# A change to a kernel

A Trainium2 kernel in raw Bass. Each change is traced through the code before it is run; then its result is given, and at the end why.

## The inputs

The reference program's inputs, by name, type and shape:

~~~text
x: float32 [64, 256, 256]
adj: float32 [256, 256]
L0_gnn_W1: float32 [256, 512]
L0_gnn_W2: float32 [512, 1024]
L0_gnn_W3: float32 [1024, 256]
L1_gnn_W1: float32 [256, 128]
L1_gnn_b1: float32 [128]
L1_gnn_W2: float32 [128, 256]
L1_gnn_b2: float32 [256]
~~~

## The kernel

This version passes the check below. Parts that the changes do not touch are left out, as marked.

~~~python
from contextlib import ExitStack
import concourse.bass as bass
from concourse import mybir
F32 = mybir.dt.float32
ALU = mybir.AluOpType
ACT = mybir.ActivationFunctionType
AX = mybir.AxisListType
P = 128
N = 256
NB = N // P
LAST = N - 2
C0 = 16
KS = 20
ROUNDS = 2
REFINE = 2
ROUNDS_OF = 16
TWO_WAY = P // ROUNDS_OF
LN_EPS = 1e-5
HOUSE = 20
CONSTS = 15
TREE = 7
JOINS = 2 * TREE + 5
SLOTS2 = 8
LEVELS = 4
NEAR = 1e-12
DEFLATE = 0.45 * 8 * 2.0 ** -24 / 2 ** 0.5
def gnn_spectral_kernel(nc, x, adj, g_w1, g_w2, g_w3, s_w1, s_b1, s_w2, s_b2, out):
    B = x.shape[0]
    F = x.shape[2]
    H1 = g_w1.shape[1]
    H2 = g_w2.shape[1]
    HS = s_w1.shape[1]
# ... lines 33 to 35 left out
    x1_dram = nc.dram_tensor("x1_dram", (B, N, F), F32, kind="Internal").ap()
    x1rows = x1_dram.rearrange("n (b p) f -> n p b f", p=P)
    with ExitStack() as ctx:
        def sb(name, shape):
            return ctx.enter_context(nc.sbuf_tensor(name, shape, F32))
        def pb(name, shape):
            return ctx.enter_context(nc.psum_tensor(name, shape, F32))
        def sem(name):
            return ctx.enter_context(nc.semaphore(name))
# ... lines 45 to 67 left out
        A = sb("A", [P, NB, N])
        tmp = sb("tmp", [P, NB, N])
        QT = sb("QT", [P, NB, N])
        V = sb("V", [P, NB, N])
# ... lines 72 to 105 left out
        Y = before_y[:, :].rearrange("p (n b) -> p n b", b=NB)
# ... lines 107 to 110 left out
        VT = shared[:, TREE * N + TREE * P:12 * N].rearrange("p (a n) -> p a n", a=3)
# ... lines 112 to 119 left out
        Z = sb("Z", [P, NB, N])
# ... lines 121 to 125 left out
        T = sb("T", [P, NB, N])
        R = sb("R", [P, NB, N])
        E = sb("E", [P, NB, N])
# ... lines 129 to 132 left out
        U = sb("U", [P, NB, N])
        UT = sb("UT", [P, NB, N])
        xl = sb("xl", [P, 2, NB, F])
        xres = sb("xr", [P, 2, NB, F])
        xin = sb("xin", [P, SLOTS2, NB, F])
        h = sb("h", [P, 2, NB, F])
        h2 = sb("h2", [P, 4, NB, F])
        stat = sb("stat", [P, 2, 6, NB])
        aggT = sb("aggT", [P, 2, FB, N])
# ... lines 142 to 145 left out
        res = sb("res", [P, 2, NB, F])
        bn = sb("bn", [P, 2, NB, 6])
        mv = sb("mv", [P, 2, NB, 2])
        rs = sb("rs", [P, 2, 4, NB])
        h2T = sb("h2T", [P, 2, FB, N])
        proj = sb("proj", [P, 2, NB, HS])
# ... lines 152 to 161 left out
        load_xl = [sem(f"load_xl{i}") for i in range(2)]
        load_xr = [sem(f"load_xr{i}") for i in range(2)]
        load_x1 = [sem(f"load_x1_{i}") for i in range(SLOTS2)]
        consts, transposed, deg_ready, deg_root = sem("consts"), sem("transposed"), sem("deg_ready"), sem("deg_root")
        dis_ready, dis_rows, qt_init, setup_v = sem("dis_ready"), sem("dis_rows"), sem("qt_init"), sem("setup_v")
# ... lines 167 to 177 left out
        gram, tz_ready, e_ready, ze_ready = sem("gram"), sem("tz_ready"), sem("e_ready"), sem("ze_ready")
        w_ready, ln2_p, bias_rows = sem("w_ready"), sem("ln2_p"), sem("bias_rows")
        unit, evac, x1_ready, x1_saved = sem("unit"), sem("evac"), sem("x1_ready"), sem("x1_saved")
        ln2_v, h2_ready = sem("ln2_v"), sem("h2_ready")
        turned, turned_saved, projected, proj_saved = (
            sem("turned"), sem("turned_saved"), sem("projected"), sem("proj_saved"))
        spectral, spec_saved, back, back_saved = sem("spectral"), sem("spec_saved"), sem("back"), sem("back_saved")
        s_out, fin_ready, shifted, stored = sem("s_out"), sem("fin_ready"), sem("shifted"), sem("stored")
        LN_AT = (1, 5)
        FROM_ONE = (v_saved, house_v, sturm_v, vec_v, evac, x1_ready, fin_ready)
        primer = sb("primer", [P, len(FROM_ONE)])
        block = ctx.enter_context(nc.Block())
        def blocks(k0):
            return range(1 if k0 + 1 >= P else 0, NB)
        def columns(k0):
            return max(k0, P) if k0 + 1 >= P else k0
        GROUPS = [(0, 3, 10, 0.64), (3, 7, 11, 0.64), (7, 10, 12, 0.64), (10, 11, 12, 0.64), (11, 12, 13, 0.64),
                  (12, 19, 13, 0.62), (19, 21, 14, 0.62)]
        WITH_STEPS = GROUPS[-1][1]
        FIRST_STEP = [sum((b - a) * n for a, b, n, _ in GROUPS[:g]) for g in range(len(GROUPS))]
        TAIL = range(FIRST_STEP[-1] + (GROUPS[-1][1] - GROUPS[-1][0]) * GROUPS[-1][2], LAST)
        PAIRS = B // 2
        REFINE_AT, REFINE_EVERY, TURN_AT, VECTORS_AT = 14, 4, 56, 60
        FIRST_ROUND = WITH_STEPS + 2
        UNITS = [(s, j, q) for s, parts in
                 (("agg", 1), ("hid", NB), ("agg2", H1B // 2), ("hid2", H2B // 2), ("g3", 1), ("res", 1))
                 for j in range(2) for q in range(parts)]
        NU = len(UNITS)
        AT = {n: i for i, n in enumerate(UNITS)}
        SIZE = {"agg": 4, "hid": 4, "agg2": 4, "hid2": 8, "g3": 16, "res": 4}
        PARTS = {"agg": 1, "hid": 1, "agg2": 1, "hid2": 2, "g3": 4, "res": 1}
        FRAGS = [(i, p, PARTS[st]) for i, (st, _, _) in enumerate(UNITS) for p in range(PARTS[st])]
        WORK = [(i, m, SIZE[st] // (2 if st == "hid" else SIZE[st])) for i, (st, _, _) in enumerate(UNITS)
                for m in range(2 if st == "hid" else SIZE[st])]
        def beside(steps, share):
            filled = [([], []) for _ in range(steps)]
            total, done = sum(size for _, _, size in WORK), 0
            for i, m, size in WORK:
                step, place = divmod(done * steps / total, 1)
                filled[int(step)][int(place >= share)].append((i, m))
                done += size
            return filled
        REFLECTORS_AT = 10
        def completed(slot):
            return [i for i, m in slot if m == (2 if UNITS[i][0] == "hid" else SIZE[UNITS[i][0]]) - 1]
        @block.sync
        def _(sp):
# ... lines 225 to 229 left out
            sp.dma_start(c2[:, :], s_b2.rearrange("(o n) -> o n", o=1).to_broadcast([P, F])).then_inc(load_w, 16)
            def load(dst, sems, pair):
                for j in range(2):
                    sp.dma_start(dst[:, j, :, :], xrows[bass.ds(2 * pair + j, 1), :, :, :]
                                 .rearrange("o p b f -> p (o b) f")).then_inc(sems[j], 16)
            def save_pair(pair):
                sp.wait_ge(x1_ready, 2 * pair + 3)
                for j in range(2):
                    sp.dma_start(x1rows[bass.ds(2 * pair + j, 1), :, :, :].rearrange("o p b f -> p (o b) f"),
                                 xres[:, j, :, :]).then_inc(x1_saved, 16)
                sp.wait_ge(x1_saved, 32 * pair + 32)
            load(xl, load_xl, 0)
            load(xres, load_xr, 0)
            sp.wait_ge(h_ready, 2)
            load(xl, load_xl, 1)
            with sp.Fori(0, PAIRS - 2) as t:
                sp.wait_ge(h_ready, 2 * t + 4)
                load(xl, load_xl, t + 2)
                save_pair(t)
                load(xres, load_xr, t + 1)
            save_pair(PAIRS - 2)
            load(xres, load_xr, PAIRS - 1)
            def load_one(b, slot):
                sp.dma_start(xin[:, slot, :, :], x1rows[bass.ds(b, 1), :, :, :]
                             .rearrange("o p b f -> p (o b) f")).then_inc(load_x1[slot], 16)
            def store_one(b, slot):
                sp.wait_ge(fin_ready, b + 2)
                sp.dma_start(outrows[bass.ds(b, 1), :, :, :].rearrange("o p b f -> p (o b) f"),
                             xin[:, slot, :, :]).then_inc(stored, 16)
                sp.wait_ge(stored, 16 * b + 16)
            for b in range(SLOTS2):
                load_one(b, b)
            save_pair(PAIRS - 1)
            with sp.Fori(0, B // SLOTS2 - 1) as t:
                for s in range(SLOTS2):
                    store_one(SLOTS2 * t + s, s)
                    load_one(SLOTS2 * (t + 1) + s, s)
            for s in range(SLOTS2):
                store_one(B - SLOTS2 + s, s)
        @block.gpsimd
        def _(pool):
            pool.memset(ones[:, :], 1.0).then_inc(consts, 1)
            pool.memset(below[:, :, :], 1.0).then_inc(consts, 1)
            pool.memset(ident[:, :, :], 0.0).then_inc(consts, 1)
            pool.memset(mhalf[:, :], -0.5).then_inc(consts, 1)
            pool.memset(Eb[:, :], 0.0).then_inc(consts, 1)
            pool.memset(V[:, :, :], 0.0).then_inc(consts, 1)
            for i, value in enumerate((-1.0 / F, 1.0 / F, LN_EPS, -1.0)):
                pool.memset(coef[:, i, :], value).then_inc(consts, 1)
            for i, first in enumerate(FROM_ONE):
# ... lines 280 to 285 left out
            pool.iota(cut[:, :], pattern=[[1, KS]], base=1, channel_multiplier=0,
                      allow_small_or_imprecise_dtypes=True).then_inc(consts, 1)
            pool.iota(cut0[:, :], pattern=[[1, C0]], base=1, channel_multiplier=C0,
                      allow_small_or_imprecise_dtypes=True).then_inc(consts, 1)
            pool.iota(index[:, :], pattern=[[P, NB]], base=0, channel_multiplier=1,
                      allow_small_or_imprecise_dtypes=True).then_inc(consts, 1)
            pool.wait_ge(consts, CONSTS)
            def keep_reflector(k, b0):
                pool.wait_ge(v_ready, k + 1)
                pool.tensor_copy(Eb[:, bass.ds(k, 1)], sc[:, 4:5])
                pool.tensor_copy(V[:, b0:NB, bass.ds(k, 1)].squeeze(2), v[:, b0:NB]).then_inc(v_saved, 1)
            def ln_minus_mean(pair, j):
                st = stat[:, j, :, :]
                n = 2 * pair + j
                pool.wait_ge(ln_sum, n + 1)
                pool.tensor_tensor(st[:, 1, :], st[:, 0, :], coef[:, 0, :], ALU.mult).then_inc(ln_mean, 1)
            def ln_scale(pair, j):
                st = stat[:, j, :, :]
                n = 2 * pair + j
                pool.wait_ge(ln_sq, n + 1)
                pool.tensor_tensor(st[:, 3, :], st[:, 2, :], coef[:, 1, :], ALU.mult).then_inc(ln_p, 1)
                pool.wait_ge(ln_p, 4 * n + 1)
                pool.tensor_tensor(st[:, 3, :], st[:, 3, :], coef[:, 2, :], ALU.add).then_inc(ln_p, 1)
                pool.wait_ge(ln_p, 4 * n + 2)
                pool.tensor_tensor(st[:, 4, :], st[:, 3, :], mhalf[:, :], ALU.pow).then_inc(ln_p, 1)
                pool.wait_ge(ln_p, 4 * n + 3)
                pool.tensor_tensor(st[:, 5, :], st[:, 1, :], st[:, 4, :], ALU.mult).then_inc(ln_p, 1)
            def add_x(pair, j):
                pool.wait_ge(load_xr[j], 16 * pair + 16)
                pool.wait_ge(evac, NU * pair + AT["res", j, 0] + 2)
                pool.tensor_tensor(xres[:, j, :, :], xres[:, j, :, :], res[:, j, :, :], ALU.add).then_inc(x1_ready, 1)
            for j in range(2):
                ln_minus_mean(0, j)
                ln_scale(0, j)
            for (first, last, steps, share), k0 in zip(GROUPS, FIRST_STEP):
                with pool.Fori(first, last) as t:
                    for s in range(steps):
                        keep_reflector(steps * t + (k0 - steps * first) + s, blocks(k0)[0])
# ... lines 324 to 327 left out
                    for j in range(2):
                        add_x(t, j)
            for k in TAIL:
                keep_reflector(k, NB - 1)
# ... lines 332 to 338 left out
                                   pattern=[[-2 * half, P // (2 * half)], [0, half]],
                                   channel_multiplier=1).then_inc(halved, 1)
                pool.wait_ge(halved, 2 * l + 2)
                pool.affine_select(out=first_halves, in_=first_halves, compare_op=ALU.is_ge, fill=0.0,
                                   base=2 * half - 1, pattern=[[2 * half, P // (2 * half)], [0, half]],
                                   channel_multiplier=-1).then_inc(halved, 1)
            pool.wait_ge(halved, 2 * TREE + 1)
            pool.wait_ge(gram_saved, 1)
            for l in range(TREE):
                pool.tensor_tensor(crossed[:, l, :, :], gramV[:, :, :],
                                   halves[:, l, :].unsqueeze(1).to_broadcast([P, 2, P]), ALU.mult).then_inc(crossed_s, 1)
            with pool.Fori(WITH_STEPS, PAIRS - 1) as t:
                for j in range(2):
                    ln_minus_mean(t + 1, j)
                    ln_scale(t + 1, j)
                for j in range(2):
                    add_x(t, j)
            for j in range(2):
                add_x(PAIRS - 1, j)
            def ln2_scalars(pair, s):
                b = 2 * pair + s
                pool.wait_ge(ln2_v, 4 * NB * pair + 4 * NB)
                pool.tensor_tensor(rs[:, s, 0, :], mv[:, s, :, 1], coef[:, 2, :], ALU.add).then_inc(ln2_p, 1)
                pool.wait_ge(ln2_p, 4 * b + 1)
                pool.tensor_tensor(rs[:, s, 1, :], rs[:, s, 0, :], mhalf[:, :], ALU.pow).then_inc(ln2_p, 1)
                pool.wait_ge(ln2_p, 4 * b + 2)
                pool.tensor_tensor(rs[:, s, 2, :], mv[:, s, :, 0], rs[:, s, 1, :], ALU.mult).then_inc(ln2_p, 1)
                pool.wait_ge(ln2_p, 4 * b + 3)
                pool.tensor_tensor(rs[:, s, 3, :], rs[:, s, 2, :], coef[:, 3, :], ALU.mult).then_inc(ln2_p, 1)
            with pool.Fori(0, PAIRS) as t:
                for s in range(2):
                    ln2_scalars(t, s)
        @block.scalar
        def _(act):
            act.wait_ge(deg_ready, 1)
            act.activation(small[:, 3, :], small[:, 2, :], ACT.Sqrt).then_inc(deg_root, 1)
            def step_root(k, c0):
                act.wait_ge(house_v, HOUSE * k + 2)
                act.activation(squares[:, c0:N], xr[:, c0:N], ACT.Square, accum_out=root_s[:, 0:1]).then_inc(sq, 1)
                act.wait_ge(sq, k + 1)
                act.activation(root_s[:, 1:2], root_s[:, 0:1], ACT.Sqrt, bias=tiny[:, 0:1]).then_inc(root, 1)
            def ln_sums(pair, j):
                act.wait_ge(load_xl[j], 16 * pair + 16)
                for b in range(NB):
                    ins = act.activation(h[:, j, b, :], xl[:, j, b, :], ACT.Copy, accum_out=stat[:, j, 0, b:b + 1])
                ins.then_inc(ln_sum, 1)
            def ln_squares(pair, j):
                act.wait_ge(ln_mean, 2 * pair + j + 1)
                for b in range(NB):
                    ins = act.activation(h[:, j, b, :], xl[:, j, b, :], ACT.Square,
                                         bias=stat[:, j, 1, b:b + 1], accum_out=stat[:, j, 2, b:b + 1])
                ins.then_inc(ln_sq, 1)
            def ln_apply(pair, j):
                act.wait_ge(ln_p, 4 * (2 * pair + j) + 4)
                for b in range(NB):
                    ins = act.activation(h[:, j, b, :], xl[:, j, b, :], ACT.Relu,
                                         bias=stat[:, j, 5, b:b + 1], scale=stat[:, j, 4, b:b + 1])
                ins.then_inc(h_ready, 1)
            LN = (ln_sums, ln_squares, ln_apply)
            def evacuate(pair, i):
                stage, j, q = UNITS[i]
                dst = {"agg": lambda: aggT[:, j, :, :], "hid": lambda: hid[:, j, q:q + 1, :],
                       "agg2": lambda: agg2T[:, j, 2 * q:2 * q + 2, :],
                       "hid2": lambda: hid2T[:, j, 2 * q:2 * q + 2, :],
                       "g3": lambda: g3[:, j, :, :], "res": lambda: res[:, j, :, :]}[stage]()
                act.wait_ge(unit, NU * pair + i + 1)
                if stage == "res":
                    act.wait_ge(x1_ready, 2 * pair + j + 1)
                act.activation(dst.rearrange("p a n -> p (a n)"), ring[i % 4][:, :],
                               ACT.Relu if stage in ("hid", "hid2") else ACT.Copy).then_inc(evac, 1)
            for j in range(2):
                for part in LN:
                    part(0, j)
            for (first, last, steps, share), k0 in zip(GROUPS, FIRST_STEP):
                work_beside = beside(steps, share)
                with act.Fori(first, last) as t:
                    for s in range(steps):
                        k = steps * t + (k0 - steps * first) + s
# ... lines 417 to 419 left out
                        for j, at in enumerate(LN_AT):
                            if 0 <= s - at < 6 and (s - at) % 2 == 0:
                                LN[(s - at) // 2](t + 1, j)
                        for i in completed(work_beside[s][0]):
# ... lines 424 to 432 left out
            def save_join(n):
                act.wait_ge(t_made, n + 1)
                if n < 2 * TREE and n % 2 == 0:
                    ins = act.activation(Gn[:, :, :].rearrange("p a n -> p (a n)"), ps[0][:, 0:2 * P],
                                         ACT.Copy, scale=-1.0)
                elif n < 2 * TREE:
                    ins = act.activation(Tt[:, :, :, :].rearrange("p o a n -> p (o a n)"), ps[1][:, :], ACT.Copy)
                elif n == 2 * TREE:
                    ins = act.activation(Rn[:, :], ps[0][:, 0:N], ACT.Copy, scale=-1.0)
                elif n == 2 * TREE + 1:
                    ins = act.activation(QT[:, :, :].rearrange("p a n -> p (a n)"), ps[1][:, :], ACT.Copy)
                elif n == 2 * TREE + 2:
                    ins = act.activation(M2[:, :], ps[0][:, 0:N], ACT.Copy)
                elif n == 2 * TREE + 3:
                    ins = act.activation(Xn[:, :], ps[0][:, N:2 * N], ACT.Copy, scale=-1.0)
                else:
                    ins = act.activation(QT[:, 1, :], ps[1][:, 0:N], ACT.Copy)
                ins.then_inc(t_saved, 1)
            def pair_body(pair, more, joins=False):
                for f, (i, part, parts) in enumerate(FRAGS):
                    if joins and 0 <= f - REFLECTORS_AT < JOINS:
                        save_join(f - REFLECTORS_AT)
                    if part < parts - 1:
                        continue
                    evacuate(pair, i)
                    for j in range(2):
                        if more and AT["hid2", j, 0] <= i < AT["hid2", j, 0] + len(LN):
                            LN[i - AT["hid2", j, 0]](pair + 1, j)
            with act.Fori(WITH_STEPS, FIRST_ROUND) as t:
                pair_body(t, True)
            pair_body(FIRST_ROUND, True, True)
            with act.Fori(FIRST_ROUND + 1, PAIRS - 2) as t:
                pair_body(t, True)
            act.wait_ge(z_root_in, 1)
            act.activation(nrm[:, 1, :], nrm[:, 0, :], ACT.Sqrt).then_inc(z_root, 1)
            pair_body(PAIRS - 2, True)
            pair_body(PAIRS - 1, False)
            def normalise(pair, slot):
                for j in range(2):
                    act.wait_ge(ln2_p, 4 * (2 * pair + j) + 4)
                    for r in range(NB):
                        ins = act.activation(h2[:, (slot + j) % 4, r, :], xin[:, slot + j, r, :], ACT.Relu,
                                             bias=rs[:, j, 3, r:r + 1], scale=rs[:, j, 1, r:r + 1])
                    ins.then_inc(h2_ready, 1)
            def save_turned(pair):
                for j in range(2):
                    act.wait_ge(turned, 2 * pair + j + 1)
                    act.activation(h2T[:, j, :, :].rearrange("p a n -> p (a n)"), p2[j][0][:, :],
                                   ACT.Copy).then_inc(turned_saved, 1)
            def save_back(pair):
                for j in range(2):
                    act.wait_ge(back, 2 * pair + j + 1)
                    act.activation(backT[:, j, :], p2[j][2][:, 0:N], ACT.Copy).then_inc(back_saved, 1)
            def second(pair, q, more):
                if more > 0:
                    save_turned(pair + 1)
                save_back(pair)
                if more > 1:
                    normalise(pair + 2, 2 * ((q + 2) % (SLOTS2 // 2)))
            normalise(0, 0)
            normalise(1, 2)
            save_turned(0)
            with act.Fori(0, B // SLOTS2 - 1) as t:
                for q in range(SLOTS2 // 2):
                    second(SLOTS2 // 2 * t + q, q, 2)
            for q in range(SLOTS2 // 2):
                second(PAIRS - SLOTS2 // 2 + q, q, SLOTS2 // 2 - 1 - q)
        @block.vector
        def _(dve):
            count = [0]
            def link(ins):
                count[0] += 1
                ins.then_inc(setup_v, 1)
                dve.wait_ge(setup_v, count[0])
            def flat(t):
                return t[:, :, :].rearrange("p b n -> p (b n)")
            link(dve.memset(tiny[:, :], 1e-30))
            dve.wait_ge(transposed, 1)
            dve.wait_ge(load_adj, 16)
# ... lines 512 to 541 left out
                def done(i):
                    dve.wait_ge(house_v, HOUSE * k + i + 1)
                def at(ins):
                    ins.then_inc(house_v, 1)
# ... lines 546 to 607 left out
            for (first, last, steps, share), k0 in zip(GROUPS, FIRST_STEP):
                with dve.Fori(first, last) as t:
                    for s in range(steps):
                        householder(steps * t + (k0 - steps * first) + s, k0, blocks(k0))
# ... lines 612 to 642 left out
                def at(ins):
                    ins.then_inc(sturm_v, 1)
                    sturm[0] += 1
                    return sturm[0]
                def minus_points(g):
                    i, n = ROUNDS_OF * g, ROUNDS_OF if g < TWO_WAY else 1
                    for d, diag in ((0, Db[:, i:i + n]), (1, Db[:, N - n - i:N - i][:, ::-1])):
                        ins = dve.tensor_tensor(piv[g % 2][:, 0:n, d, :],
                                                diag.unsqueeze(2).to_broadcast([P, n, W]),
                                                pts.unsqueeze(1).to_broadcast([P, n, W]), ALU.subtract)
                        made = at(ins)
                    return made
# ... lines 655 to 742 left out
            RF, QF = Rfb[:, 0:N - 1, :], Qfb[:, 1:N, :]
# ... lines 744 to 826 left out
                link(dve.tensor_tensor(t1, Z[:, :, m - 1:N:size], Eabs[:, m - 1:N:size].unsqueeze(1)
                                       .to_broadcast([P, NB, nodes]), ALU.mult))
                link(dve.tensor_tensor(t2, Z[:, :, m:N:size], Eb[:, m - 1:N:size].unsqueeze(1)
                                       .to_broadcast([P, NB, nodes]), ALU.mult))
                link(dve.tensor_tensor(t1, t1, t2, ALU.add))
                link(dve.tensor_tensor(t1, t1, mass, ALU.mult))
                link(dve.tensor_reduce(sgn[:, 1, :], t1, AX.X, ALU.add))
                link(dve.tensor_scalar(sgn[:, 2, :], sgn[:, 1, :], 0.0, 2.0, ALU.is_lt, ALU.mult))
                link(dve.tensor_scalar(sgn[:, 2, :], sgn[:, 2, :], -1.0, None, ALU.add))
                link(dve.tensor_tensor(sgn[:, 0, :], sgn[:, 1, :], sgn[:, 2, :], ALU.mult))
                link(dve.tensor_scalar(sgn[:, 0, :], sgn[:, 0, :], -1.0, thr[:, 0:1], ALU.mult, ALU.is_gt))
                link(dve.tensor_tensor(sgn[:, 2, :], sgn[:, 2, :], sgn[:, 3, :], ALU.subtract))
                link(dve.tensor_tensor(sgn[:, 2, :], sgn[:, 2, :], sgn[:, 0, :], ALU.mult))
                link(dve.tensor_tensor(sgn[:, 3, :], sgn[:, 3, :], sgn[:, 2, :], ALU.add))
            for b in range(NB):
                ins = dve.tensor_scalar(Z[:, b, :], Z[:, b, :], sgn[:, 3, b:b + 1], None, ALU.mult)
            ins.then_inc(z_ready, 1)
            dve.wait_ge(z_turned, 2)
            dve.tensor_copy(flat(Zt), ps[0][:, :]).then_inc(zt_ready, 1)
            dve.wait_ge(u_made, 1)
            dve.tensor_copy(flat(U), ps[1][:, :]).then_inc(u_saved, 1)
            dve.tensor_copy(flat(UT), ps[2][:, :]).then_inc(u_saved, 1)
            dve.wait_ge(bias_rows, 1)
            dve.wait_ge(u_saved, 2)
            link(dve.tensor_tensor(c2[:, :], c2[:, :], ps[3][:, N:2 * N], ALU.add))
            link(dve.tensor_scalar(floor, ps[3][:, 0:HS], -1.0, None, ALU.mult))
            link(dve.tensor_reduce(usum[:, :], U[:, :, :], AX.X, ALU.add))
            for b in range(NB):
                link(dve.tensor_scalar(shift[:, b, :], c2[:, :], usum[:, b:b + 1], None, ALU.mult))
            def statistics(j, slot, turn):
                dve.wait_ge(load_x1[slot], 16 * turn + 16)
                for r in range(NB):
                    dve.bn_stats(bn[:, j, r, :], xin[:, slot, r, :]).then_inc(ln2_v, 1)
            def aggregate(j):
                for r in range(NB):
                    dve.bn_aggr(mv[:, j, r, :], bn[:, j, r, :]).then_inc(ln2_v, 1)
            def save_proj(pair, j):
                dve.wait_ge(projected, 2 * pair + j + 1)
                dve.tensor_copy(proj[:, j, :, :].rearrange("p a d -> p (a d)"),
                                p2[j][1][:, 0:NB * HS]).then_inc(proj_saved, 1)
            def save_spec(pair, j):
                dve.wait_ge(spectral, 2 * pair + j + 1)
                dve.tensor_tensor(spec[:, j, :, :],
                                  p2[j][1][:, NB * HS:2 * NB * HS].rearrange("p (a d) -> p a d", a=NB),
                                  floor.unsqueeze(1).to_broadcast([P, NB, HS]), ALU.max).then_inc(spec_saved, 1)
            def add_shift(j, slot):
                dve.tensor_tensor(xin[:, slot, :, :], xin[:, slot, :, :], shift[:, :, :], ALU.add).then_inc(shifted, 1)
            def add_x1(pair, j, slot):
                dve.wait_ge(s_out, 2 * pair + j + 1)
                dve.wait_ge(shifted, 2 * pair + j + 1)
                dve.tensor_tensor(xin[:, slot, :, :], p2[j][3][:, :].rearrange("p (a n) -> p a n", a=NB),
                                  xin[:, slot, :, :], ALU.add).then_inc(fin_ready, 1)
            def body(pair, q, more, turn):
                for j in range(2):
                    save_proj(pair, j)
                for j in range(2):
                    save_spec(pair, j)
                if more:
                    after = (q + 2) % (SLOTS2 // 2)
                    dve.wait_ge(ln2_v, 4 * NB * (pair + 2))
                    for j in range(2):
                        statistics(j, 2 * after + j, turn + (q + 2) // (SLOTS2 // 2))
                    dve.wait_ge(ln2_v, 4 * NB * (pair + 2) + 2 * NB)
                    dve.wait_ge(h2_ready, 2 * pair + 4)
                else:
                    dve.wait_ge(h2_ready, 2 * pair + 2)
                add_shift(0, 2 * q)
                if more:
                    for j in range(2):
                        aggregate(j)
                add_shift(1, 2 * q + 1)
                for j in range(2):
                    add_x1(pair, j, 2 * q + j)
            for pair in range(2):
                if pair > 0:
                    dve.wait_ge(ln2_v, 4 * NB * pair)
                    dve.wait_ge(h2_ready, 2 * pair)
                for j in range(2):
                    statistics(j, 2 * pair + j, 0)
                dve.wait_ge(ln2_v, 4 * NB * pair + 2 * NB)
                for j in range(2):
                    aggregate(j)
            with dve.Fori(0, B // SLOTS2 - 1) as t:
                for q in range(SLOTS2 // 2):
                    body(SLOTS2 // 2 * t + q, q, True, t)
            for q in range(SLOTS2 // 2):
                body(PAIRS - SLOTS2 // 2 + q, q, q < SLOTS2 // 2 - 2, B // SLOTS2 - 1)
        @block.tensor
        def _(pe):
            pe.wait_ge(consts, CONSTS)
            pe.wait_ge(load_adj, 16)
            for b in range(NB):
                for c in range(NB):
                    ins = pe.transpose(ps[7][:, N * c + P * b:N * c + P * b + P],
                                       adj_sb[:, b, P * c:P * c + P], ident[:, 0, 0:P])
            ins.then_inc(transposed, 1)
            def row(dst, col, bl):
                for b in bl:
                    ins = pe.transpose(dst[:, P * b:P * b + P], col(b).to_broadcast([P, P]), ident[:, 0, 0:P])
                return ins
            pe.wait_ge(dis_ready, 1)
            row(p_q, lambda b: small[:, 7, b:b + 1], range(NB)).then_inc(dis_rows, 1)
            def group(dst, terms):
                return [(dst, a, b, n == 0, n == len(terms) - 1) for n, (a, b) in enumerate(terms)]
            def unit_matmuls(i):
# ... lines 932 to 939 left out
                if stage == "agg2":
                    return sum([group(half[c], [(hid[:, j, b, P * (2 * q + c):P * (2 * q + c) + P], weightT[:, b, :])
                                                for b in range(NB)]) for c in range(2)], [])
                if stage == "hid2":
                    return sum([group(half[c], [(w2[:, d, P * (2 * q + c):P * (2 * q + c) + P], agg2T[:, j, d, :])
                                                for d in range(H1B)]) for c in range(2)], [])
# ... lines 946 to 950 left out
            BEFORE = {"hid": "agg", "agg2": "hid", "hid2": "agg2", "g3": "hid2", "res": "g3"}
            def unit_waits(pair, i):
                stage, j, _ = UNITS[i]
                if stage == "agg":
                    pe.wait_ge(h_ready, 2 * pair + j + 1)
                    pe.wait_ge(evac, NU * pair + 1)
                else:
                    need = max(n for n, (st, jj, _) in enumerate(UNITS) if st == BEFORE[stage] and jj == j)
                    pe.wait_ge(evac, NU * pair + max(need, i - 4) + 2)
            def work(pair, i, first, last):
                if first == 0:
                    unit_waits(pair, i)
                mms = unit_matmuls(i)
                for dst, a, b, start, stop in mms[first:last]:
                    ins = pe.matmul(dst, a, b, start=start, stop=stop)
                if last == len(mms):
                    ins.then_inc(unit, 1)
            def fragment(pair, f):
                i, part, parts = FRAGS[f]
                n = len(unit_matmuls(i)) // parts
                work(pair, i, n * part, n * part + n)
            def step_x(k, bl):
                pe.wait_ge(col_ready, k + 1)
                row(p_x, lambda b: xc[:, b:b + 1], bl).then_inc(xrow, 1)
            def step_q(k, bl):
                pe.wait_ge(q_ready, k + 1)
                row(p_q, lambda b: qcol[:, b:b + 1], bl).then_inc(qrow, 1)
            pe.wait_ge(load_w, 16 * 7)
            pe.wait_ge(w_ready, 1)
            for (first, last, steps, share), k0 in zip(GROUPS, FIRST_STEP):
                bl = blocks(k0)
                work_beside = beside(steps, share)
                with pe.Fori(first, last) as t:
                    for s in range(steps):
                        k = steps * t + (k0 - steps * first) + s
# ... lines 986 to 997 left out
            pe.matmul(p_x[:, 5:6], A[:, NB - 1, N - 2:N - 1].to_broadcast([P, P]), ident[:, NB - 1, N - 1:N],
                      start=True, stop=True).then_inc(diag_rows, 1)
            pe.wait_ge(v_saved, LAST + 1)
            for a in range(2):
# ... lines 1002 to 1006 left out
            ins.then_inc(gram_v, 1)
            with pe.Fori(WITH_STEPS, FIRST_ROUND) as t:
                for f in range(len(FRAGS)):
                    fragment(t, f)
# ... lines 1011 to 1016 left out
            def cross(l):
                if l == 0:
                    pe.wait_ge(t0_ready, 1)
                    pe.wait_ge(crossed_s, TREE)
                    pe.wait_ge(found_ready, 1)
                else:
                    pe.wait_ge(t_saved, 2 * l)
                for a in range(2):
                    ins = pe.matmul(ps[0][:, P * a:P * a + P], crossed[:, l, a, :], Tt[:, 0, a, :],
                                    start=True, stop=True)
                ins.then_inc(t_made, 1)
            def join(l):
                pe.wait_ge(t_saved, 2 * l + 1)
                for a in range(2):
                    upper, lower = ps[1][:, P * a:P * a + P], ps[1][:, N + P * a:N + P * a + P]
                    pe.matmul(upper, eye, Tt[:, 0, a, :], start=True, stop=False)
                    pe.matmul(upper, Tt[:, 1, a, :], Gn[:, a, :], start=False, stop=True)
                    pe.matmul(lower, eye, Tt[:, 1, a, :], start=True, stop=False)
                    ins = pe.matmul(lower, Gn[:, a, :], Tt[:, 1, a, :], start=False, stop=True)
                ins.then_inc(t_made, 1)
            def first_rows(_):
                pe.wait_ge(t_saved, 2 * TREE)
                pe.matmul(ps[0][:, 0:N], Tt[:, 0, 0, :], VT[:, 0:2, :].rearrange("p a n -> p (a n)"), start=True, stop=True).then_inc(t_made, 1)
            def first_applied(_):
                pe.wait_ge(t_saved, 2 * TREE + 1)
                for b in range(NB):
                    pe.matmul(ps[1][:, N * b:N * b + N], eye, ident[:, b, :], start=True, stop=False)
                    ins = pe.matmul(ps[1][:, N * b:N * b + N], VT[:, b, :], Rn[:, :], start=False, stop=True)
                ins.then_inc(t_made, 1)
            def second_rows(_):
                pe.wait_ge(t_saved, 2 * TREE + 2)
                pe.matmul(ps[0][:, 0:N], V[:, 1, P:2 * P], QT[:, 1, :], start=True, stop=True).then_inc(t_made, 1)
            def second_solved(_):
                pe.wait_ge(t_saved, 2 * TREE + 3)
                pe.matmul(ps[0][:, N:2 * N], Tt[:, 0, 1, :], M2[:, :], start=True, stop=True).then_inc(t_made, 1)
            def second_applied(_):
                pe.wait_ge(t_saved, 2 * TREE + 4)
                pe.matmul(ps[1][:, 0:N], eye, QT[:, 1, :], start=True, stop=False)
                pe.matmul(ps[1][:, 0:N], VT[:, 2, :], Xn[:, :], start=False, stop=True).then_inc(t_made, 1)
            joins = [(part, l) for l in range(TREE) for part in (cross, join)]
            joins += [(part, 0) for part in (first_rows, first_applied, second_rows, second_solved, second_applied)]
            for f in range(len(FRAGS)):
# ... lines 1059 to 1061 left out
                fragment(FIRST_ROUND, f)
            with pe.Fori(FIRST_ROUND + 1, PAIRS - 2) as t:
                for f in range(len(FRAGS)):
                    fragment(t, f)
            def product(bank, lhs, rhs):
                for m in range(NB):
                    for b in range(NB):
                        ins = pe.matmul(bank[:, N * m:N * m + N], lhs[:, b, P * m:P * m + P], rhs[:, b, :],
                                        start=b == 0, stop=b == NB - 1)
                return ins
            def eigenvalue_row():
                pe.wait_ge(lam_ready, 1)
                row(ps[3], lambda b: lam[:, b:b + 1], range(NB)).then_inc(lam_top, 1)
            def turn_z(n):
                pe.wait_ge(z_ready, n + 1)
                for b in range(NB):
                    for c in range(NB):
                        ins = pe.transpose(ps[0][:, N * c + P * b:N * c + P * b + P], Z[:, b, P * c:P * c + P],
                                           ident[:, 0, 0:P])
                ins.then_inc(z_turned, 1)
            def gram_and_tz(n):
                pe.wait_ge(zt_ready, n + 1)
                product(ps[1], Zt, Zt)
                product(ps[2], T, Zt).then_inc(gram, 1)
            def ztz(n):
                pe.wait_ge(tz_ready, n + 1)
                product(ps[0], Zt, up).then_inc(gram, 1)
            def correction(n):
                pe.wait_ge(e_ready, n + 1)
                product(ps[1], Z, E)
                product(ps[2], E, Z).then_inc(ze_ready, 1)
            def eigenvectors(_):
                pe.wait_ge(zt_ready, REFINE + 2)
                product(ps[1], QT, Zt)
                product(ps[2], Zt, QT).then_inc(u_made, 1)
                pe.matmul(ps[3][:, N:2 * N], c1[:, 0:1].to_broadcast([P, P]), v2[:, :], start=True, stop=True)
                pe.transpose(ps[3][:, 0:P], c1[:, 0:1].to_broadcast([P, P]), ident[:, 0, 0:P]).then_inc(bias_rows, 1)
            pe.wait_ge(t_saved, JOINS)
            eigenvalue_row()
            between = [(turn_z, 0)] + [(part, n) for n in range(REFINE) for part in (gram_and_tz, ztz, correction)]
            BETWEEN = dict(zip(range(REFINE_AT, 2 * len(FRAGS), REFINE_EVERY), between))
            BETWEEN[TURN_AT] = (turn_z, 1)
            BETWEEN[VECTORS_AT] = (eigenvectors, 0)
            for n in range(2 * len(FRAGS)):
                if n in BETWEEN:
                    part, arg = BETWEEN[n]
                    part(arg)
                fragment(PAIRS - 2 + n // len(FRAGS), n % len(FRAGS))
            def run(mms):
                for dst, a, b, start, stop in mms:
                    ins = pe.matmul(dst, a, b, start=start, stop=stop)
                return ins
            def turn_features(pair, s):
                for j in range(2):
                    pe.wait_ge(h2_ready, 2 * pair + j + 1)
                    for f in range(FB):
                        for r in range(NB):
                            ins = pe.transpose(p2[j][0][:, N * f + P * r:N * f + P * r + P],
                                               h2[:, 2 * s + j, r, P * f:P * f + P], ident[:, 0, 0:P])
                    ins.then_inc(turned, 1)
            def second(pair, s, more):
                for j in range(2):
                    pe.wait_ge(turned_saved, 2 * pair + j + 1)
                    run(sum([group(p2[j][1][:, HS * r:HS * r + HS],
                                   [(h2T[:, j, f, P * r:P * r + P], v1[:, f, :]) for f in range(FB)])
                             for r in range(NB)], [])).then_inc(projected, 1)
                for j in range(2):
                    pe.wait_ge(proj_saved, 2 * pair + j + 1)
                    run(sum([group(p2[j][1][:, HS * (NB + m):HS * (NB + m) + HS],
                                   [(U[:, r, P * m:P * m + P], proj[:, j, r, :]) for r in range(NB)])
                             for m in range(NB)], [])).then_inc(spectral, 1)
                if more:
                    turn_features(pair + 1, (s + 1) % 2)
                for j in range(2):
                    pe.wait_ge(spec_saved, 2 * pair + j + 1)
                    run(group(p2[j][2][:, 0:N],
                              [(spec[:, j, m, :], UT[:, m, :]) for m in range(NB)])).then_inc(back, 1)
                for j in range(2):
                    pe.wait_ge(back_saved, 2 * pair + j + 1)
                    pe.wait_ge(fin_ready, 2 * pair + 1)
                    run(sum([group(p2[j][3][:, F * m:F * m + F], [(backT[:, j, P * m:P * m + P], v2[:, :])])
                             for m in range(NB)], [])).then_inc(s_out, 1)
            turn_features(0, 0)
            pe.wait_ge(u_saved, 2)
            with pe.Fori(0, PAIRS // 2 - 1) as t:
                for s in range(2):
                    second(2 * t + s, s, True)
            for s in range(2):
                second(PAIRS - 2 + s, s, s == 0)
_INS = ["x", "adj", "L0_gnn_W1", "L0_gnn_W2", "L0_gnn_W3", "L1_gnn_W1", "L1_gnn_b1", "L1_gnn_W2", "L1_gnn_b2"]
_OUTS = [((64, 256, 256), "float32")]
def kernel(**inputs):
    import numpy as _np
    import concourse.bacc as _bacc
    from concourse import mybir as _mybir
    from concourse.bass_utils import run_bass_kernel_spmd as _run
    nc = _bacc.Bacc("TRN2", target_bir_lowering=False, num_devices=1)
    arrays, args = {}, []
    for name in _INS:
        a = _np.ascontiguousarray(inputs[name])
        arrays[f"in_{name}_dram"] = a
        args.append(nc.dram_tensor(f"in_{name}_dram", a.shape, _mybir.dt.from_np(a.dtype), kind="ExternalInput").ap())
    for i, (shape, dtype) in enumerate(_OUTS):
        dt = _mybir.dt.from_np(_np.dtype(dtype))
        args.append(nc.dram_tensor(f"out_{i}_dram", shape, dt, kind="ExternalOutput").ap())
# ... lines 1167 to 1170 left out
~~~

## The check

Each version is built for the chip and then run in the instruction-level simulator with its race detector on. The run must end, and the outputs must be finite and agree with the reference within bounds. A version can fail by a data race, a semaphore race, a deadlock, NaN or inf, wrong values, a read of memory that it has not written, or a refusal by the build. The simulator fills memory that was never written with NaN and refuses most reads of bytes that still belong to an earlier tile. The race detector takes semaphore waits and drains, with what follows from them, as order. Queue order serves between TensorE's matmuls and transposes, except in the row-tile case below; on another engine it does not order a compute instruction's write after an earlier compute instruction's read, whatever the distance. It also counts as data races, when nothing orders them, two engines on one PSUM bank and 32-partition quadrant, reads included; two matmuls from different row tiles of one tiling mode into one bank and quadrant; and two Pool instructions in which different Q7 cores both read or both write the same 16 partitions, the cores being counted from each operand's start partition. A wait on an engine's compute instruction covers its earlier compute instructions. Most reads of SBUF or PSUM bytes last written under another tensor's name are refused, padding included.

## Change 1, to the kernel above

~~~diff
--- before.py
+++ after.py
@@ -247,8 +247,6 @@
                 load(xl, load_xl, t + 2)
                 save_pair(t)
                 load(xres, load_xr, t + 1)
-            save_pair(PAIRS - 2)
-            load(xres, load_xr, PAIRS - 1)
             def load_one(b, slot):
                 sp.dma_start(xin[:, slot, :, :], x1rows[bass.ds(b, 1), :, :, :]
                              .rearrange("o p b f -> p (o b) f")).then_inc(load_x1[slot], 16)
@@ -259,6 +257,8 @@
                 sp.wait_ge(stored, 16 * b + 16)
             for b in range(SLOTS2):
                 load_one(b, b)
+            save_pair(PAIRS - 2)
+            load(xres, load_xr, PAIRS - 1)
             save_pair(PAIRS - 1)
             with sp.Fori(0, B // SLOTS2 - 1) as t:
                 for s in range(SLOTS2):
@@ -353,8 +353,6 @@
                     ln_scale(t + 1, j)
                 for j in range(2):
                     add_x(t, j)
-            for j in range(2):
-                add_x(PAIRS - 1, j)
             def ln2_scalars(pair, s):
                 b = 2 * pair + s
                 pool.wait_ge(ln2_v, 4 * NB * pair + 4 * NB)
@@ -365,7 +363,12 @@
                 pool.tensor_tensor(rs[:, s, 2, :], mv[:, s, :, 0], rs[:, s, 1, :], ALU.mult).then_inc(ln2_p, 1)
                 pool.wait_ge(ln2_p, 4 * b + 3)
                 pool.tensor_tensor(rs[:, s, 3, :], rs[:, s, 2, :], coef[:, 3, :], ALU.mult).then_inc(ln2_p, 1)
-            with pool.Fori(0, PAIRS) as t:
+            for pair in range(2):
+                for s in range(2):
+                    ln2_scalars(pair, s)
+            for j in range(2):
+                add_x(PAIRS - 1, j)
+            with pool.Fori(2, PAIRS) as t:
                 for s in range(2):
                     ln2_scalars(t, s)
         @block.scalar
@@ -448,6 +451,13 @@
                 else:
                     ins = act.activation(QT[:, 1, :], ps[1][:, 0:N], ACT.Copy)
                 ins.then_inc(t_saved, 1)
+            def normalise(pair, slot):
+                for j in range(2):
+                    act.wait_ge(ln2_p, 4 * (2 * pair + j) + 4)
+                    for r in range(NB):
+                        ins = act.activation(h2[:, (slot + j) % 4, r, :], xin[:, slot + j, r, :], ACT.Relu,
+                                             bias=rs[:, j, 3, r:r + 1], scale=rs[:, j, 1, r:r + 1])
+                    ins.then_inc(h2_ready, 1)
             def pair_body(pair, more, joins=False):
                 for f, (i, part, parts) in enumerate(FRAGS):
                     if joins and 0 <= f - REFLECTORS_AT < JOINS:
@@ -458,6 +468,8 @@
                     for j in range(2):
                         if more and AT["hid2", j, 0] <= i < AT["hid2", j, 0] + len(LN):
                             LN[i - AT["hid2", j, 0]](pair + 1, j)
+                    if not more and i == AT["hid2", 1, 2]:
+                        normalise(0, 0)
             with act.Fori(WITH_STEPS, FIRST_ROUND) as t:
                 pair_body(t, True)
             pair_body(FIRST_ROUND, True, True)
@@ -467,13 +479,6 @@
             act.activation(nrm[:, 1, :], nrm[:, 0, :], ACT.Sqrt).then_inc(z_root, 1)
             pair_body(PAIRS - 2, True)
             pair_body(PAIRS - 1, False)
-            def normalise(pair, slot):
-                for j in range(2):
-                    act.wait_ge(ln2_p, 4 * (2 * pair + j) + 4)
-                    for r in range(NB):
-                        ins = act.activation(h2[:, (slot + j) % 4, r, :], xin[:, slot + j, r, :], ACT.Relu,
-                                             bias=rs[:, j, 3, r:r + 1], scale=rs[:, j, 1, r:r + 1])
-                    ins.then_inc(h2_ready, 1)
             def save_turned(pair):
                 for j in range(2):
                     act.wait_ge(turned, 2 * pair + j + 1)
@@ -489,9 +494,8 @@
                 save_back(pair)
                 if more > 1:
                     normalise(pair + 2, 2 * ((q + 2) % (SLOTS2 // 2)))
-            normalise(0, 0)
+            save_turned(0)
             normalise(1, 2)
-            save_turned(0)
             with act.Fori(0, B // SLOTS2 - 1) as t:
                 for q in range(SLOTS2 // 2):
                     second(SLOTS2 // 2 * t + q, q, 2)
@@ -841,8 +845,26 @@
             for b in range(NB):
                 ins = dve.tensor_scalar(Z[:, b, :], Z[:, b, :], sgn[:, 3, b:b + 1], None, ALU.mult)
             ins.then_inc(z_ready, 1)
+            def statistics(j, slot, turn):
+                dve.wait_ge(load_x1[slot], 16 * turn + 16)
+                for r in range(NB):
+                    dve.bn_stats(bn[:, j, r, :], xin[:, slot, r, :]).then_inc(ln2_v, 1)
+            def aggregate(j):
+                for r in range(NB):
+                    dve.bn_aggr(mv[:, j, r, :], bn[:, j, r, :]).then_inc(ln2_v, 1)
+            def first_statistics(pair):
+                if pair > 0:
+                    dve.wait_ge(ln2_v, 4 * NB * pair)
+                    dve.wait_ge(h2_ready, 2 * pair)
+                for j in range(2):
+                    statistics(j, 2 * pair + j, 0)
+                dve.wait_ge(ln2_v, 4 * NB * pair + 2 * NB)
+                for j in range(2):
+                    aggregate(j)
+            first_statistics(0)
             dve.wait_ge(z_turned, 2)
             dve.tensor_copy(flat(Zt), ps[0][:, :]).then_inc(zt_ready, 1)
+            first_statistics(1)
             dve.wait_ge(u_made, 1)
             dve.tensor_copy(flat(U), ps[1][:, :]).then_inc(u_saved, 1)
             dve.tensor_copy(flat(UT), ps[2][:, :]).then_inc(u_saved, 1)
@@ -853,13 +875,6 @@
             link(dve.tensor_reduce(usum[:, :], U[:, :, :], AX.X, ALU.add))
             for b in range(NB):
                 link(dve.tensor_scalar(shift[:, b, :], c2[:, :], usum[:, b:b + 1], None, ALU.mult))
-            def statistics(j, slot, turn):
-                dve.wait_ge(load_x1[slot], 16 * turn + 16)
-                for r in range(NB):
-                    dve.bn_stats(bn[:, j, r, :], xin[:, slot, r, :]).then_inc(ln2_v, 1)
-            def aggregate(j):
-                for r in range(NB):
-                    dve.bn_aggr(mv[:, j, r, :], bn[:, j, r, :]).then_inc(ln2_v, 1)
             def save_proj(pair, j):
                 dve.wait_ge(projected, 2 * pair + j + 1)
                 dve.tensor_copy(proj[:, j, :, :].rearrange("p a d -> p (a d)"),
@@ -897,15 +912,6 @@
                 add_shift(1, 2 * q + 1)
                 for j in range(2):
                     add_x1(pair, j, 2 * q + j)
-            for pair in range(2):
-                if pair > 0:
-                    dve.wait_ge(ln2_v, 4 * NB * pair)
-                    dve.wait_ge(h2_ready, 2 * pair)
-                for j in range(2):
-                    statistics(j, 2 * pair + j, 0)
-                dve.wait_ge(ln2_v, 4 * NB * pair + 2 * NB)
-                for j in range(2):
-                    aggregate(j)
             with dve.Fori(0, B // SLOTS2 - 1) as t:
                 for q in range(SLOTS2 // 2):
                     body(SLOTS2 // 2 * t + q, q, True, t)
~~~

### Trace

1. Hunks in order.
   - SP: `save_pair(PAIRS - 2)` and the `xres` load of the last pair move behind the eight `load_one`. Touches `x1rows`, `xin`, `load_x1`, `x1_saved`.
   - Pool: `add_x(PAIRS - 1, j)` moves behind `ln2_scalars` of pairs 0 and 1; the loop starts at 2. Touches `rs`, `mv`, `ln2_p`, `x1_ready`.
   - ACT: `normalise` is defined earlier; `normalise(0, 0)` runs inside the last `pair_body` after `AT["hid2", 1, 2]`; `save_turned(0)` precedes `normalise(1, 2)`. Touches `h2`, `h2_ready`, `turned_saved`.
   - DVE: first statistics of pair 0 move before the last `Zt` copy, those of pair 1 before the U copies; the old block goes. Touches `bn`, `mv`, `ln2_v`.

2. SP. `B` = 64, `PAIRS` = 32. The Fori runs t = 0..29; its last save waits `x1_ready` >= 61 and `x1_saved` >= 960, so rows 0..59 of x1 have landed. `load_one` reads 0..7. Saving pair 30 then needs `x1_ready` 63, the primer plus 62. Those come from Pool's loop, whose last t is 30. Pair 30's `xres` was loaded at t = 29, and pair 31's load still follows the save of pair 30. This closes.

3. Unit numbering. `hid2` has size 8 from two groups of H1B, so H1B = 4; `AT["hid2", 1, 2]` needs at least three q. The size 16 of `g3` and the schedule fit H2B = 8. Then agg is 0-1, hid 2-5, agg2 6-9, hid2 10-17, g3 18-19, res 20-21, NU = 22. There are 36 fragments: n = 56 is pair 31 fragment 20, and n = 60 is fragment 24. Unit 16 occupies fragments 22-23.

4. Can the new waits form a cycle? DVE signals `z_ready`, then does statistics 0 (loads issued, `ln2_v` 4, then 8). Pool makes `ln2_p` 8. PE does `turn_z(1)` at fragment 20; DVE copies `Zt`, `zt_ready` = 4, then waits `h2_ready` 2. ACT gives that after evacuating unit 16, which PE computes before `eigenvectors`. DVE then raises `ln2_v` to 16; Pool makes `ln2_p` 16 and does `add_x(31, 0)`. ACT's res j = 1 wait, `x1_ready` >= 64, is met by that. No cycle.

5. Are `bn`, `mv` and `rs` reused safely? Pair 1 statistics wait `ln2_v` 8 and `h2_ready` 2; the latter follows `ln2_p` 8, so Pool has read `mv`. Pool rewrites `rs` after `ln2_v` 16, which itself follows `h2_ready` 2. `h2` slots 0-1 and 2-3 differ. Closed by `dve.wait_ge(h2_ready, 2 * pair)`.

6. What did the old `h2_ready` order for PE? `turn_features(0, 0)` waits `pe.wait_ge(h2_ready, 2 * pair + j + 1)`, then writes `p2[j][0]`. Formerly `h2_ready` 1 came after every ACT evacuation and, through `ln2_p` and `ln2_v`, after DVE's reads of `ps[1]`, `ps[2]` and `ps[3]`. Now it comes after unit 16's evacuation only, with DVE known only through statistics 0. The wait `u_saved` >= 2 stands after `turn_features(0, 0)`.

7. What else has PE waited for by then? Unit 21 waits `evac` >= 22*31 + max(19, 17) + 2, which is the primer plus units through 19. Unit 20, in `ring[0]`, and unit 21, in `ring[1]`, are uncovered. `zt_ready` 4 covers `ps[0]`. `ps[1]` and `ps[2]` are read by `dve.tensor_copy(flat(U), ps[1][:, :])` and its neighbour, and `ps[3]` by the `c2` addition, none of them waited for.

8. Which banks are `p2[0][0]` and `p2[1][0]`? The definition is left out. Each is a whole 2 KiB bank, since `save_turned` reads all 512 columns, and the two are live together, so at most one can be `ps[0]`. Refinement uses `ps[0]` to `ps[3]` between fragments, so the ring lies in the other four. The remaining bank is therefore one of `ps[1..3]` (DVE still reading), `ring[0..1]` (ACT still evacuating), or `ring[2..3]`, which alone are covered. With four consecutive banks per j, `p2[1][0]` is `ps[4]`, natural for `ring[0]`: unit 20's evacuation reads it while PE transposes into it, unordered. An interleaved layout meets the U copies instead.

9. The Trainium skill's PSUM page says TensorE writes and ScalarE or VectorE reads on one bank and quadrant collide without hardware arbitration. PE's queue order says nothing about ACT's read.

10. `save_turned(0)` before `normalise(1, 2)`: PE writes `p2[j][1]` after `turned_saved`, which follows all ACT evacuations, and after `u_saved` 2. Only `ps[3]` would remain exposed there, depending on the layout.

11. Forecast: no cycle, stale input or wrong index was found. The early `h2_ready` loses the order that protected the first feature transposes from the last PSUM evacuations. Only an unusual bank assignment would avoid the overlap, so a PSUM data race is expected first.

Verdict before the run: it fails with a data race (chance of passing: 12 in 100).

### Result

The version failed with a data race.

~~~text
PsumBankConflict: PSUM bank conflict (core 0): Activation READ(ps4) and the earlier PE WRITE(ps4) both use PSUM bank 4, partitions 0-31, and nothing orders them: the earlier instruction is PE instruction #5308 and engine Activation is only synchronized with PE instructions through #5296.
Prior Instruction I-19653 :  PE Matmult out=[dt.float32@ps4_set+384:[[512, 128], [1, 128]]] in=[dt.float32@ident_set:[[512, 128], [1, 128]], dt.float32@h2_set+896:[[2048, 128], [1, 128]]] start_tensor_calc=True stop_tensor_calc=True is_transpose=True tile_size=(128, 128) tile_position=(0, 0)  update:S[turned]++1
Current Instruction I-3934 : ACT Activation wait:S[x1_ready]>=63 out=[dt.float32@res_set:[[1024, 128], [1, 512]]] in=[dt.float32@ps4_set:[[512, 128], [1, 512]], 0, 1, 0] func=ActivationFunctionType.Copy  update:S[evac]++1
~~~

## Trying a fix

Step 8 found this, with steps 6 and 7: the `Activation READ(ps4)` waiting for `x1_ready` 63 is unit 20's evacuation of pair 31; PE #5308, reading `h2_set+896`, is the j = 1 transpose into `p2[1][0]`. A repair must make PE await the last `evac` before `turn_features(0, 0)`.

~~~diff
--- before.py
+++ after.py
@@ -1148,4 +1148,5 @@
                     run(sum([group(p2[j][3][:, F * m:F * m + F], [(backT[:, j, P * m:P * m + P], v2[:, :])])
                              for m in range(NB)], [])).then_inc(s_out, 1)
+            pe.wait_ge(evac, NU * PAIRS + 1)
             turn_features(0, 0)
             pe.wait_ge(u_saved, 2)
~~~

The primer and 22 * 32 evacuations bring `evac` to 705, the awaited value, so both uncovered ring reads precede the transposes. ACT's last evacuation needs `x1_ready` 64 from Pool, which needs `ln2_v` 16 and `h2_ready` 2, none from these transposes, so no cycle appears. `p2[0][0]` is likely `ps[0]`, covered by `zt_ready` 4; a bank among `ps[1]` to `ps[3]` would still race with DVE's late reads. Chance of passing: 88 in 100.

The patched version passed the check.

The run confirms that the wait orders the ps4 read and adds no cycle; it was not run on a chip. The patch cures the fault. "A repair must make PE await the last `evac`" is too strong for the fault that the message names: 1 + 31 * 22 + 21 = 704 covers unit 20, and only j = 1 was named. The wait also holds the j = 0 transposes. Whether they need it depends on the bank of `p2[0][0]`, a guess at a left-out line: in `ps[0]` they do not, in `ring[1]` they would need unit 21's evacuation, and so 705.

## Why change 1 failed

The rule is in the check: two engines on one PSUM bank and quadrant need an order, and TensorE's queue gives none against ACT. Before the change, `normalise(0, 0)` followed `pair_body(PAIRS - 1, False)`, so `h2_ready` carried that order.

By the code, a chip could be harmed too: nothing keeps the transposes from overwriting the `res` result before ACT has saved it. The PSUM page adds that a simultaneous TensorE write and ScalarE read collide without arbitration.

The trace in hindsight. The forecast was right, by the right cause. Steps 6 to 8 decided it and hold: the early `h2_ready`, the wait that stops at unit 19, and unit 20 in `ring[0]`. Step 8's "natural for `ring[0]`" was a guess, because the definitions of `p2` and `ring` are left out; the message confirms ps4 for both. Steps 3 and 4 rest partly on inferred block counts and on `zt_ready` increments in left-out lines. The patched version adds no wait for DVE's late reads and passes, which fits a `p2[0][0]` outside `ps[1]` to `ps[3]`, likely `ps[0]`. It also settles step 10's doubt about `ps[3]` for the check.

To carry over. When a producer is moved ahead of PSUM evacuations on its engine, list what its semaphore used to imply for the consumer, and check every PSUM bank the consumer writes next against the evacuations still pending.
